# A change to a kernel

A Trainium2 kernel in Tile for eight cores. Each change is traced through the code before it is run; then its result is given, and at the end why.

## The inputs

From the reference program:

~~~python
kernel_name = 'mk_adj_resnorm_d4_adj_r2_f6f165'
~~~

The reference program's inputs, by name, type and shape, before any split over the cores:

~~~text
x: bfloat16 [4096, 128]
adj: bfloat16 [4096, 4096]
L0_gnn_W1: bfloat16 [128, 128]
L0_gnn_f1: bfloat16 [4096]
L0_gnn_W2: bfloat16 [128, 128]
L0_gnn_f2: bfloat16 [4096]
L1_gnn_beta: bfloat16 [1]
L2_gnn_W_msg: bfloat16 [128, 128]
L2_gnn_b_msg: bfloat16 [128]
L2_gnn_W_ih: bfloat16 [384, 128]
L2_gnn_W_hh: bfloat16 [384, 128]
L2_gnn_b_ih: bfloat16 [384]
L2_gnn_b_hh: bfloat16 [384]
L3_gnn_W_self: bfloat16 [128, 128]
L3_gnn_W_neigh: bfloat16 [128, 128]
~~~

## The kernel

This version passes the check below.

~~~python
import concourse.bass as bass
from concourse import mybir
from concourse.replica_groups import CoreAddress, get_dma_mask_from_physical, logical_to_physical_core_id
F32 = mybir.dt.float32
BF16 = mybir.dt.bfloat16
ALU = mybir.AluOpType
ACT = mybir.ActivationFunctionType
ENG = mybir.EngineType
ROWS = ("core_a", "core_b", "hbm")
GROUP = [list(range(8))]
EPS = 1e-5
EPS_N = 1e-7 * EPS / (128.0 + 1e-7)
CHUNKS = ((0, 1), (1, 1), (2, 2))
OUTS = ((0, 2), (2, 1), (3, 1))
def input_shard_spec():
    return {
        "adj": (ROWS, None),
        "L0_gnn_f1": (ROWS,),
        "L0_gnn_f2": (ROWS,),
    }
def kernel(tc, ins, outs):
    nc = tc.nc
    x, adj, out = ins["x"], ins["adj"], outs[0]
    V, S, T, G = nc.vector, nc.scalar, nc.tensor, nc.gpsimd
    with (
        tc.sbuf_pool(name="const", bufs=1) as const,
        tc.sbuf_pool(name="work", bufs=2) as work,
        tc.psum_pool(name="accp", bufs=1) as accp,
    ):
        ones = const.tile([128, 128], BF16, name="ones")
        V.memset(ones[:], 1.0)
        ident = const.tile([128, 128], BF16, name="ident")
        G.affine_select(out=ident[:], in_=ones[:], compare_op=ALU.is_equal, fill=0.0, base=0,
                        pattern=[[-1, 128]], channel_multiplier=1)
        epsc = const.tile([128, 1], F32, name="epsc")
        V.memset(epsc[:], EPS)
        mhalf = const.tile([128, 4], F32, name="mhalf")
        V.memset(mhalf[:], -0.5)
        adjn = const.tile([128, 8, 4, 512], BF16, name="adjn")
        xall = const.tile([128, 8, 4, 128], BF16, name="xall")
        adjv = adj[:, :].rearrange("(p t) (r c) -> p r t c", t=4, c=512)
        xv = x[:, :].rearrange("(r p t) d -> p r t d", p=128, t=4)
        w = {}
        def load_w(eng, *ks):
            for k in ks:
                w[k] = const.tile([128, 128], BF16, name=k)
                eng.dma_start(out=w[k][:], in_=ins[k][:, :])
        f1 = const.tile([128, 4], BF16, name="f1")
        def load_adj(r, a=0, b=4):
            nc.sync.dma_start(out=adjn[:, r, a:b, :], in_=adjv[:, r, a:b, :])
        def load_x(r):
            nc.sync.dma_start(out=xall[:, r, :, :], in_=xv[:, r, :, :])
        for r in range(8):
            if r == 6:
                nc.sync.dma_start(out=f1[:], in_=ins["L0_gnn_f1"][:].rearrange("(p t) -> p t", t=4))
                load_w(nc.sync, "L0_gnn_W1")
            if r == 7:
                load_x(7)
            load_adj(r, 0, 2)
            load_adj(r, 2, 4)
            if r < 7:
                load_x(r)
        load_w(nc.sync, "L0_gnn_W2")
        f2 = const.tile([128, 4], BF16, name="f2")
        nc.sync.dma_start(out=f2[:], in_=ins["L0_gnn_f2"][:].rearrange("(p t) -> p t", t=4))
        beta = const.tile([128, 1], BF16, name="beta")
        nc.sync.dma_start(out=beta[:], in_=ins["L1_gnn_beta"][:].unsqueeze(0).to_broadcast([128, 1]))
        for k in ("L2_gnn_W_ih", "L2_gnn_W_hh"):
            w[k] = const.tile([128, 3, 128], BF16, name=k)
            nc.sync.dma_start(out=w[k][:], in_=ins[k][:, :].rearrange("(g p) d -> p g d", p=128))
        load_w(nc.sync, "L2_gnn_W_msg", "L3_gnn_W_self", "L3_gnn_W_neigh")
        pid = nc.sync.partition_id()
        xloc = const.tile([128, 4, 128], BF16, name="xloc")
        nc.sync.dma_start(out=xloc[:], in_=x[bass.ds(pid * 512, 512), :].rearrange("(p t) d -> p t d", t=4))
        bmsg = const.tile([128, 1], BF16, name="bmsg")
        nc.sync.dma_start(out=bmsg[:], in_=ins["L2_gnn_b_msg"][:].rearrange("(p o) -> p o", o=1))
        bih = const.tile([128, 3], BF16, name="bih")
        nc.sync.dma_start(out=bih[:], in_=ins["L2_gnn_b_ih"][:].rearrange("(g p) -> p g", p=128))
        bhh = const.tile([128, 3], BF16, name="bhh")
        nc.sync.dma_start(out=bhh[:], in_=ins["L2_gnn_b_hh"][:].rearrange("(g p) -> p g", p=128))
        brow = const.tile([128, 384], BF16, name="brow")
        G.memset(brow[:], 0.0)
        nc.sync.dma_start(out=brow[0:1, :], in_=ins["L2_gnn_b_ih"][:].unsqueeze(0))
        nc.sync.dma_start(out=brow[1:2, :], in_=ins["L2_gnn_b_hh"][:].unsqueeze(0))
        AT = const.tile([128, 8, 4, 512], BF16, name="AT")
        ET = const.tile([128, 8, 4, 512], BF16, name="ET")
        sets = []
        for k in range(3):
            sets.append([const.tile([128, 8, n * 130], BF16, name="g%d_%d" % (k, c)) for c, (_, n) in enumerate(CHUNKS)])
        names = {"s1": 0, "xw2": 1, "s2": 0, "xn": 1, "x1": 2, "x2": 0, "x3": 1, "fin": 2}
        wid = {n: (130 if n in ("x1", "xw2") else 128) for n in names}
        chs = {n: (OUTS if n == "fin" else CHUNKS) for n in names}
        gfull = {n: [sets[s][c] for c in range(3)] for n, s in names.items()}
        gat = {n: [gfull[n][c][:, :, 0:chs[n][c][1] * wid[n]] for c in range(3)] for n in names if n != "fin"}
        mine = {n: [const.tile([128, chs[n][c][1], wid[n]], BF16, name="m_%s%d" % (n, c)) for c in range(3)] for n in names}
        for n in ("x2", "x3"):
            mine[n] = [mine[n][c][:] for c in range(2)] + [mine[n][2][:, k:k + 1, :] for k in range(2)]
            gat[n] = gat[n][:2] + [gfull[n][2][:, :, k * 128:(k + 1) * 128] for k in range(2)]
        gfull["fin"] = [sets[2][2], sets[0][2], sets[0][2]]
        gat["fin"] = [sets[2][2][:, :, 0:256], sets[0][2][:, :, 0:128], sets[0][2][:, :, 128:256]]
        fin_sems = [4 * list(names).index("fin") + c for c in range(3)]
        for c in range(3):
            V.memset(mine["x1"][c][:, :, 128:130], 1.0)
            V.memset(mine["xw2"][c][:, :, 128:130], 1.0)
        cc_cm = tc.collective(replica_groups=GROUP, shared_outs=[g[:] for s in sets for g in s], sems=4 * len(names))
        cc = cc_cm.__enter__()
        order = list(names)
        def gather(n, c):
            sem = cc.sems[order.index(n) * 4 + c]
            inc = cc.remote_dma_broadcast_einops(gat[n][c], mine[n][c][:, :, :].rearrange("p t d -> p (t d)"),
                                                 remote_sem=sem, repeat="R p f -> S p R f")
            cc.wait_inc(sem, inc, acquire=[gat[n][c]])
        def xj(n, c, r, tt):
            wd = wid[n]
            return gfull[n][c][:, r, tt * wd:(tt + 1) * wd]
        plan = []
        def at(t, fn, *a):
            plan.append((t, len(plan), fn, a))
        def chain(t, steps):
            for d, fn in steps:
                at(t, fn)
                t += d + 0.2
            return t
        def run():
            for t, _, fn, a in sorted(plan, key=lambda e: e[:2]):
                fn(*a)
        pools = {}
        def open_pool(key, **kw):
            cm = tc.psum_pool(name=key, **kw)
            pools[key] = (cm, cm.__enter__())
        def close_pool(key):
            pools.pop(key)[0].__exit__(None, None, None)
        def bank(shape, dt, name):
            return pools["pp"][1].tile(shape, dt, name=name, tag="pp")
        ms = tc.manual_schedule(engines={ENG.PE, ENG.DVE, ENG.Activation, ENG.Pool})
        ms.__enter__()
        open_pool("pp", bufs=4)
        wtmp = const.tile([128, 4], BF16, name="wtmp")
        S.activation(wtmp[:], ones[:, 0:4], ACT.Exp)
        pwarm = bank([128, 512], F32, "pwarm")
        for k in range(23):
            T.matmul(pwarm[:, 0:128], ones[:], ones[:], start=True, stop=True)
        acc1 = [accp.tile([128, n * 128], F32, name="a%d" % c, tag="a%d" % c) for c, (_, n) in enumerate(CHUNKS)]
        amx = const.tile([128, 4, 512], BF16, name="amx")
        def load_tr(r, h):
            if r == 7 and h == 1:
                for g in range(2):
                    pt = bank([128, 2, 256], BF16, "pt")
                    for t in range(2):
                        for q in range(2):
                            T.transpose(pt[:, q, t * 128:(t + 1) * 128], adjn[:, r, 2 * h + t, 2 * g + q:512:4], ident[:])
                    (V.tensor_copy if g else S.copy)(AT[:, r, 2 * g:2 * g + 2, 256:512], pt[:])
                return
            pt = bank([128, 4, 256], BF16, "pt")
            for t in range(2):
                for q in range(4):
                    T.transpose(pt[:, q, t * 128:(t + 1) * 128], adjn[:, r, 2 * h + t, q:512:4], ident[:])
            o = AT[:, r, :, h * 256:(h + 1) * 256]
            if h == 0:
                V.tensor_copy(o, pt[:])
            else:
                S.copy(o, pt[:])
        def load_max(r):
            if r == 1:
                V.tensor_tensor(amx[:], adjn[:, 0, :, :], adjn[:, 1, :, :], ALU.max)
            elif r > 1:
                V.tensor_tensor(amx[:], amx[:], adjn[:, r, :, :], ALU.max)
        def load_mm(r, gs):
            for g in gs:
                t0, nt = CHUNKS[g]
                for t in range(4):
                    T.matmul(acc1[g][:], xall[:, r, t, :], AT[:, r, t, t0 * 128:(t0 + nt) * 128],
                             start=(r == 0 and t == 0), stop=(r == 7 and t == 3))
        load_tr(0, 0)
        load_tr(0, 1)
        for r in range(1, 7):
            load_tr(r, 0)
            load_tr(r, 1)
            load_max(r)
            load_mm(r - 1, (0, 1, 2))
        load_tr(7, 0)
        load_max(7)
        load_mm(6, (0, 1))
        T1 = 20.0
        MM = 0.066
        def proj_chain(n, wt, c, accs, relu, scale):
            t0, nt = CHUNKS[c]
            h = {}
            def a():
                h["y"] = work.tile([128, nt * 128], BF16, name="yT%d" % c)
                if relu:
                    V.tensor_scalar(h["y"][:], accs[c][:], 0.0, None, ALU.max)
                elif c < 2:
                    S.copy(h["y"][:], accs[c][:])
                else:
                    V.tensor_copy(h["y"][:], accs[c][:])
            def b():
                h["p"] = bank([128, nt, 128], F32, "ps")
                for k in range(nt):
                    T.matmul(h["p"][:, k, :], h["y"][:, k * 128:(k + 1) * 128], wt[:], start=True, stop=True)
            def d():
                if scale is None:
                    V.tensor_copy(mine[n][c][:, :, 0:128], h["p"][:])
                else:
                    V.tensor_tensor(mine[n][c][:, :, 0:128], h["p"][:],
                                    scale[:, t0:t0 + nt].unsqueeze(2).to_broadcast([128, nt, 128]), ALU.mult)
                gather(n, c)
            return [(0.26, a), (0.1, b), (0.26, d)]
        at(T1, load_mm, 7, (0,))
        at(T1 + 0.26, load_mm, 7, (1,))
        at(T1 + 0.52, load_mm, 6, (2,))
        at(T1 + 1.04, load_tr, 7, 1)
        at(T1 + 2.1, load_mm, 7, (2,))
        for c, off in enumerate((0.45, 0.75, 2.8)):
            chain(T1 + off, proj_chain("s1", w["L0_gnn_W1"], c, acc1, False, f1))
        def stage(n, natural, T0, posts, width=128, seeded=None, gaps=(0, 0), planned=False, extra=(0,) * 4, fine=False):
            accs = []
            gs = [(t * 128, 128) for t in range(4)] if natural else [(t0 * 128, k * 128) for t0, k in CHUNKS]
            def mm(g, c, r, tt, st, sp):
                if not accs:
                    accs.extend(accp.tile([128, width if natural else wd_], F32, name="a%d" % q, tag="a%d" % q)
                                for q, (_, wd_) in enumerate(gs))
                if seeded and st:
                    seeded(g, accs)
                a = AT[:, r, CHUNKS[c][0] + tt, gs[g][0]:gs[g][0] + gs[g][1]]
                st = st and not seeded
                if natural:
                    T.matmul(accs[g][:], a, gfull[n][c][:, r, tt * wid[n]:tt * wid[n] + width], start=st, stop=sp)
                else:
                    T.matmul(accs[g][:], xj(n, c, r, tt), a, start=st, stop=sp)
            t = T0
            done = []
            parts = [(0, (0,)), (1, (0,))] + ([(2, (0,)), (2, (1,))] if fine else [(2, (0, 1))])
            for p, (c, tts) in enumerate(parts):
                if p:
                    t += gaps[p - 1]
                for g in range(len(gs)):
                    for tt in tts:
                        for r in range(8):
                            at(t, mm, g, c, r, tt, p == 0 and r == 0, p == len(parts) - 1 and tt == 1 and r == 7)
                            t += gs[g][1] / 128 * MM * ((1, 1.5, 1.9)[g] if fine and not natural and p == 3 else 1)
                    if p == len(parts) - 1:
                        t += extra[g]
                        done.append(t)
            for k, td in enumerate(done):
                (put if planned else chain)(td + (0.0 if planned else 0.2), posts(k, accs))
            return t
        def warm(t0, t1, every, pool, tag):
            h = {}
            def go():
                if not h:
                    h["t"] = pool().tile([128, 128], F32, name="wm", tag=tag)
                T.matmul(h["t"][:], ones[:], ones[:], start=True, stop=True)
            t = t0
            while t < t1:
                at(t, go)
                t += every
        am = const.tile([128, 4], BF16, name="am")
        amrow = const.tile([128, 512], BF16, name="amrow")
        bwrow = const.tile([128, 512], BF16, name="bwrow")
        bw = const.tile([128, 4], BF16, name="bw")
        hold = {}
        def spread(key, src, dst):
            def a():
                d = work.tile([128, 4, 128], BF16, name="dg")
                V.tensor_tensor(d[:], ident[:].unsqueeze(1).to_broadcast([128, 4, 128]),
                                src[:].unsqueeze(2).to_broadcast([128, 4, 128]), ALU.mult)
                hold[key] = d
            def b():
                hold[key, 1] = bank([128, 512], F32, "pr")
                T.matmul(hold[key, 1][:], ones[:], hold[key][:].rearrange("p t d -> p (t d)"), start=True, stop=True)
            def c():
                V.tensor_copy(dst[:], hold[key, 1][:])
            return [(0.4, a), (0.5, b), (0.4, c)]
        def rm1():
            V.tensor_tensor(amx[:, :, 0:256], amx[:, :, 0:256], amx[:, :, 256:512], ALU.max)
            V.tensor_tensor(amx[:, :, 0:128], amx[:, :, 0:128], amx[:, :, 128:256], ALU.max)
            V.tensor_reduce(am[:], amx[:, :, 0:128], mybir.AxisListType.X, ALU.max)
        f2f = const.tile([128, 4], F32, name="f2f")
        def bw1():
            V.tensor_copy(f2f[:], f2[:])
            c2 = work.tile([128, 4], F32, name="c2")
            V.tensor_scalar(c2[:], am[:], 1.0, 1e9, ALU.subtract, ALU.mult)
            V.tensor_tensor(c2[:], c2[:], c2[:], ALU.mult)
            b2 = work.tile([128, 3], F32, name="b2")
            V.tensor_copy(b2[:, 0:1], beta[:])
            V.tensor_scalar(b2[:, 1:2], beta[:], b2[:, 0:1], float(2.0 ** 50), ALU.mult, ALU.mult)
            V.tensor_scalar(b2[:, 2:3], beta[:], 1.0 / (128.0 + 1e-7), None, ALU.mult)
            V.tensor_scalar(bw[:], c2[:], b2[:, 1:2], b2[:, 2:3], ALU.is_lt, ALU.mult)
        difs = {}
        def f_dif(r, h, eng):
            d = work.tile([128, 2, 512], BF16, name="dif", bufs=4)
            eng.tensor_tensor(d[:], AT[:, r, 2 * h:2 * h + 2, :], amrow[:].unsqueeze(1).to_broadcast([128, 2, 512]), ALU.subtract)
            difs[r, h] = d
        def f_exp(r, h):
            S.activation(ET[:, r, 2 * h:2 * h + 2, :], difs[r, h][:], ACT.Exp, scale=1e9)
        todo = [(r, h) for h in range(2) for r in range(8)]
        def exps(t, k, eng=V):
            for q in range(k):
                if todo:
                    rh = todo.pop(0)
                    at(t, f_dif, *rh, eng)
                    t += 0.65 if eng is V else 1.9
                    at(t + 0.15, f_exp, *rh)
        wT = const.tile([128, 7, 128], BF16, name="wT")
        bmsgf = const.tile([128, 1], F32, name="bmsgf")
        bin_ = const.tile([128, 1], F32, name="bin_")
        bhn = const.tile([128, 1], F32, name="bhn")
        cen = const.tile([128, 128], BF16, name="cen")
        wsi = const.tile([128, 2, 128], BF16, name="wsi")
        w3h = const.tile([128, 384], BF16, name="w3h")
        w15 = const.tile([128, 384], BF16, name="w15")
        def gc1():
            pw = bank([128, 8, 128], BF16, "pw")
            T.transpose(pw[:, 0, :], w["L2_gnn_W_msg"][:], ident[:])
            for g in range(3):
                T.transpose(pw[:, 1 + g, :], w["L2_gnn_W_ih"][:, g, :], ident[:])
                T.transpose(pw[:, 4 + g, :], w["L2_gnn_W_hh"][:, g, :], ident[:])
            hold["pw"] = pw
        def gc1v():
            V.tensor_copy(wT[:], hold["pw"][:, 0:7, :])
            V.tensor_scalar(cen[:], ident[:], 1.0 / 128.0, None, ALU.subtract)
            V.tensor_copy(wsi[:, 0, :], w["L3_gnn_W_neigh"][:])
            V.tensor_tensor(wsi[:, 1, :], w["L3_gnn_W_self"][:], ident[:], ALU.add)
        def gc2():
            pc = bank([128, 3, 128], F32, "pc")
            T.matmul(pc[:, 0, :], cen[:], ident[:], start=True, stop=True)
            T.matmul(pc[:, 1, :], cen[:], wsi[:, 0, :], start=True, stop=True)
            T.matmul(pc[:, 2, :], cen[:], wsi[:, 1, :], start=True, stop=True)
            V.tensor_scalar(w3h[:], pc[:].rearrange("p a b -> p (a b)"), 0.5, None, ALU.mult)
            V.tensor_scalar(w15[:], pc[:].rearrange("p a b -> p (a b)"), 1.5, None, ALU.mult)
            V.tensor_copy(bmsgf[:], bmsg[:])
            V.tensor_copy(bin_[:], bih[:, 2:3])
            V.tensor_scalar(bhn[:], bhh[:, 2:3], 0.5, None, ALU.mult)
        rdeg = const.tile([128, 4], F32, name="rdeg")
        T2 = T1 + 3.5
        at(T1 + 3.2, gc1)
        at(T1 + 3.8, rm1)
        chain(T1 + 5.5, spread("am", am, amrow))
        exps(T2 + 3.9, 1, G)
        exps(T2 + 4.1, 2)
        T3 = stage("s1", False, T2, lambda c, accs: proj_chain("xw2", w["L0_gnn_W2"], c, accs, True, None))
        exps(T2 + 7.6, 1)
        def post3(t, accs):
            c = min(t, 2)
            def a():
                V.tensor_scalar(mine["s2"][c][:, t - CHUNKS[c][0], :], accs[t][:, 0:128], f2f[:, t:t + 1], None, ALU.mult)
                if t != 2:
                    gather("s2", c)
            def b():
                V.tensor_scalar(rdeg[:, t:t + 1], accs[t][:, 128:129], 1.0, None, ALU.max)
            return [(0.3, a), (0.1, b)]
        at(T3 + 1.2, bw1)
        exps(T3 + 1.6, 2, G)
        exps(T3 + 2.1, 2)
        at(T3 + 3.4, gc1v)
        at(T3 + 4.2, gc2)
        T4 = stage("xw2", True, T3, post3, width=129)
        for q in range(3):
            exps(T4 - 2.8 + 1.06 * q, 1)
        chain(T4 + 0.5, spread("bw", bw, bwrow))
        exps(T4 + 0.9, 1, G)
        at(T4 + 1.0, lambda: V.reciprocal(rdeg[:], rdeg[:]))
        exps(T4 + 2.0, 5)
        qT = const.tile([128, 512], BF16, name="qT")
        def bn(z, key):
            hold[key, "st"] = work.tile([128, 6], F32, name="st", bufs=6)
            V.bn_stats(hold[key, "st"][:], z)
        def aggr(key):
            hold[key] = work.tile([128, 2], F32, name="mv", bufs=8)
            V.bn_aggr(hold[key][:], hold[key, "st"][:])
        def add_eps(o, key, eps):
            V.tensor_scalar(o, hold[key][:, 1:2], float(eps), None, ALU.add)
        def pow_(key, k):
            hold[key, "rs"] = work.tile([128, k], F32, name="rs%d" % k, bufs=6)
            G.tensor_tensor(hold[key, "rs"][:], hold[key, "ve"][:], mhalf[:, 0:k], ALU.pow)
        def ve(key, k):
            hold[key, "ve"] = work.tile([128, k], F32, name="ve%d" % k, bufs=6)
        def norm(o, z, key, r):
            V.tensor_scalar(o, z, hold[key][:, 0:1], r, ALU.subtract, ALU.mult)
        def put(t, steps):
            for o, fn in steps:
                at(t + o, fn)
        def post4(t, accs):
            c = min(t, 2)
            k = t - CHUNKS[c][0]
            key = ("4", t)
            pair = ("4p", c)
            sl = slice(t * 128, (t + 1) * 128)
            h = {}
            def b():
                aggr(key)
                ve(key, 1)
                add_eps(hold[key, "ve"][:], key, EPS_N)
                if t != 3:
                    ve(pair, 1 if t < 2 else 2)
                add_eps(hold[pair, "ve"][:, max(t - 2, 0):max(t - 1, 1)], key, EPS)
            def d():
                h["xn"] = work.tile([128, 128], BF16, name="xn")
                norm(h["xn"][:], accs[t][:], key, hold[key, "rs"][:])
            def e():
                if t < 2:
                    h["pt"] = bank([128, 128], BF16, "ptq")
                else:
                    h["pt"] = accp.tile([128, 128], BF16, name="ptq%d" % t, tag="a%d" % (t - 2))
                T.transpose(h["pt"][:], h["xn"][:], ident[:])
            def f():
                (S.copy if t < 2 else V.tensor_copy)(mine["xn"][c][:, k, :], h["pt"][:])
                if t != 2:
                    gather("xn", c)
            def g():
                V.tensor_tensor(qT[:, sl], h["pt"][:], bwrow[:, sl], ALU.mult)
            def i():
                norm(mine["x1"][c][:, k, 0:128], accs[t][:], key, hold[pair, "rs"][:, max(t - 2, 0):max(t - 1, 1)])
                if t != 2:
                    gather("x1", c)
            o = 1.06 * (t - 3)
            steps = [(o + 0.2, lambda: bn(accs[t][:], key)), (o + 0.53, b), (o + 0.95, lambda: pow_(key, 1)), (o + 1.65, d),
                     (o + 2.12, e), (o + 2.4, f), (o + 2.45, g), ((-0.45, 1.3, 3.9, 4.2)[t], i)]
            if t != 2:
                steps.append(((-1.65, 0.45, 0, 2.95)[t], lambda: pow_(pair, 2 if t == 3 else 1)))
            return [(a - o, fn) for a, fn in steps]
        T5 = stage("s2", True, T4, post4, planned=True,
                   seeded=lambda g, accs: T.matmul(accs[g][:], ident[:], xloc[:, g, :], start=True, stop=False))
        att_cm = tc.sbuf_pool(name="att", bufs=3)
        def open_att():
            close_pool("pp")
            open_pool("sps", bufs=2, reuse_waits="tile")
            pools["att"] = (att_cm, att_cm.__enter__())
        oacc = []
        def open_o():
            oacc.extend(accp.tile([128, 129], F32, name="o%d" % t, tag="a%d" % t) for t in range(4))
        units = []
        for half in range(2):
            for c in range(2):
                for r in (0, 4):
                    units.append((half * 256, 2, [(c, r + q, 0) for q in range(4)]))
            if half == 0:
                for r in (0, 2, 4, 6):
                    units.append((0, 2, [(2, r + q // 2, q % 2) for q in range(4)]))
        for t in (2, 3):
            for r in (0, 4):
                units.append((t * 128, 1, [(2, r + q // 2, q % 2) for q in range(8)]))
        nu = len(units)
        Ps = {}
        def scores(k):
            i0, nt, bl = units[k]
            sp = pools["sps"][1].tile([128, len(bl), nt * 128], F32, name="sp", tag="sp")
            for q, (c, r, tt) in enumerate(bl):
                T.matmul(sp[:, q, :], xj("xn", c, r, tt), qT[:, i0:i0 + nt * 128], start=True, stop=True)
            e = pools["att"][1].tile([128, len(bl), nt * 128], BF16, name="e")
            S.activation(e[:], sp[:], ACT.Exp)
            Ps[k] = e
        def mask(k):
            i0, nt, bl = units[k]
            e = Ps[k]
            P = pools["att"][1].tile([128, len(bl), nt * 128], BF16, name="P")
            c, r, _ = bl[0]
            if c < 2:
                V.tensor_tensor(P[:], e[:], ET[:, r:r + 4, c, i0:i0 + nt * 128], ALU.mult)
            else:
                V.tensor_tensor(P[:].rearrange("p (a b) i -> p a b i", b=2), e[:].rearrange("p (a b) i -> p a b i", b=2),
                                ET[:, r:r + len(bl) // 2, 2:4, i0:i0 + nt * 128], ALU.mult)
            Ps[k] = P
        first = [True] * 4
        def pv_mm(k):
            i0, nt, bl = units[k]
            for t in range(i0 // 128, i0 // 128 + nt):
                lastu = max(q for q in range(nu) if units[q][0] <= t * 128 < units[q][0] + units[q][1] * 128)
                o = t * 128 - i0
                for q, (c, r, tt) in enumerate(bl):
                    T.matmul(oacc[t][:], Ps[k][:, q, o:o + 128], gfull["x1"][c][:, r, tt * 130:tt * 130 + 129],
                             start=first[t], stop=(k == lastu and q == len(bl) - 1))
                    first[t] = False
        TA = T5 + 1.0
        UN = 1.06
        tk = lambda k: TA + UN * k
        at(TA - 0.1, open_att)
        at(tk(2) + 0.35, open_o)
        for k in range(nu):
            at(tk(k), scores, k)
            at(tk(k) + (1.75 if k < nu - 1 else 1.45), mask, k)
            at(tk(k) + 2.52, pv_mm, k)
        T6 = tk(nu - 1) + 3.05
        x2T = const.tile([128, 512], BF16, name="x2T")
        def post5(T0, ts, slack=0.0):
            n = len(ts)
            key = ("5", ts[0])
            zs = {}
            def a(t):
                zs[t] = work.tile([128, 128], F32, name="z", bufs=4)
                zs[t, 1] = work.tile([128, 1], F32, name="rz", bufs=4)
                V.reciprocal(zs[t, 1][:], oacc[t][:, 128:129])
            def b(t):
                c = min(t, 2)
                V.scalar_tensor_tensor(zs[t][:], oacc[t][:, 0:128], zs[t, 1][:], mine["x1"][c][:, t - CHUNKS[c][0], 0:128], ALU.mult, ALU.add)
            def d(k):
                if k == 0:
                    ve(key, n)
                add_eps(hold[key, "ve"][:, k:k + 1], ("5", ts[k], 1), EPS)
            def e(k):
                t = ts[k]
                zs[t, 2] = work.tile([128, 128], BF16, name="x2n", bufs=3)
                norm(zs[t, 2][:], zs[t][:], ("5", t, 1), hold[key, "rs"][:, k:k + 1])
            def scratch(t, dt, name):
                if t < 2:
                    return accp.tile([128, 128], dt, name="%s%d" % (name, t), tag="a%d" % t)
                return bank([128, 128], dt, name)
            def f(t):
                zs[t, 3] = scratch(t, BF16, "pt")
                T.transpose(zs[t, 3][:], zs[t, 2][:], ident[:])
            def g(t):
                V.tensor_copy(x2T[:, t * 128:(t + 1) * 128], zs[t, 3][:])
            def i(t):
                zs[t, 4] = scratch(t, F32, "px")
                T.matmul(zs[t, 4][:], x2T[:, t * 128:(t + 1) * 128], wT[:, 0, :], start=True, stop=True)
            def j(t):
                V.tensor_copy(mine["x2"][t][:, 0, :], zs[t, 4][:])
                gather("x2", t)
            for k, t in enumerate(ts):
                at(T0 + 0.08 * k, a, t)
                at(T0 + 0.25 + 0.3 * k, b, t)
                at(T0 + 0.65 + 0.3 * k, lambda t: bn(zs[t][:], ("5", t, 1)), t)
                at(T0 + 1.0 + 0.3 * k, lambda t: aggr(("5", t, 1)), t)
                at(T0 + 1.2 + 0.3 * k, d, k)
                o = T0 + 2.3 + 0.3 * k + slack
                for q, (dt_, fn) in enumerate(((0, e), (0.45, f), (0.75, g), (1.1, i), (1.4, j))):
                    at(o + dt_, fn, k if q == 0 else t)
            at(T0 + 1.45 + 0.3 * (n - 1), pow_, key, n)
        post5(tk(7) + 3.2, (0, 1), 1.0)
        post5(tk(13) + 3.55, (2,))
        post5(tk(15) + 3.2, (3,))
        def close_att():
            close_pool("sps")
            open_pool("pp", bufs=4, reuse_waits="tile")
        at(T6, close_att)
        hn = const.tile([128, 512], BF16, name="hn")
        def prep6(t):
            sl = slice(t * 128, (t + 1) * 128)
            h = {}
            def a():
                h["ph"] = bank([128, 128], F32, "ph")
                T.matmul(h["ph"][:], wT[:, 6, :], x2T[:, sl], start=True, stop=True)
            def b():
                S.activation(hn[:, sl], h["ph"][:], ACT.Identity, scale=0.5, bias=bhn[:])
            return [(0, a), (0.3, b)]
        for t, o in enumerate((0.5, 0.8, 3.5, 5.5)):
            put(T6 + o, prep6(t))
        s3 = const.tile([128, 4, 128], F32, name="s3")
        def post6(c, accs):
            steps = []
            for k in range(CHUNKS[c][1]):
                steps += gru(CHUNKS[c][0] + k, accs, c, k, (0, 0.3, 0, 1.0)[CHUNKS[c][0] + k])
            return steps
        def gru(t, accs, c, k, lag):
            sl = slice(t * 128, (t + 1) * 128)
            h = {}
            def wt(key, dt):
                h[key] = work.tile([128, 128], dt, name=key, bufs=3)
                return h[key]
            def relu():
                S.activation(wt("msg", BF16)[:], accs[c][:, k * 128:(k + 1) * 128], ACT.Relu, bias=bmsgf[:])
            def pre():
                h["p"] = accp.tile([128, 3, 128], F32, name="gates%d" % t, tag="a%d" % (3, 0, 1, 2)[t])
                h["z3"] = bank([128, 384], F32, "z3")
                T.matmul(h["z3"][:], x2T[:, sl], w15[:], start=True, stop=False)
                for g in range(2):
                    T.matmul(h["p"][:, g, :], wT[:, 4 + g, :], x2T[:, sl], start=(g == 0), stop=False)
                    T.matmul(h["p"][:, g, :], brow[:, g * 128:(g + 1) * 128], ones[:], start=False, stop=False)
            def rz():
                for g in range(2):
                    T.matmul(h["p"][:, g, :], wT[:, 1 + g, :], h["msg"][:], start=False, stop=(g == 1))
            def trz():
                h["trz"] = work.tile([128, 2, 128], BF16, name="trz", bufs=3)
                S.activation(h["trz"][:], h["p"][:, 0:2, :], ACT.Tanh, scale=0.5)
            def v():
                V.tensor_tensor(wt("v", BF16)[:], h["trz"][:, 0, :], hn[:, sl], ALU.mult)
            def pv():
                T.matmul(h["p"][:, 2, :], wT[:, 3, :], h["msg"][:], start=True, stop=False)
                T.matmul(h["p"][:, 2, :], ident[:], hn[:, sl], start=False, stop=False)
                T.matmul(h["p"][:, 2, :], ident[:], h["v"][:], start=False, stop=True)
            def ozg():
                G.tensor_tensor(wt("u", BF16)[:], h["trz"][:, 1, :], x2T[:, sl], ALU.mult)
                G.tensor_scalar(wt("oz", BF16)[:], h["trz"][:, 1, :], -1.0, 1.0, ALU.mult, ALU.add)
            def nt():
                S.activation(wt("nT", BF16)[:], h["p"][:, 2, :], ACT.Tanh, bias=bin_[:])
            def z3g():
                T.matmul(h["z3"][:], h["u"][:], w3h[:], start=False, stop=False)
            def et():
                V.tensor_tensor(wt("eT", BF16)[:], h["oz"][:], h["nT"][:], ALU.mult)
            def z3e():
                T.matmul(h["z3"][:], h["eT"][:], w3h[:], start=False, stop=True)
            def var():
                bn(h["z3"][:, 0:128], ("6", t))
            def var2():
                aggr(("6", t))
                ve(("6", t), 1)
                add_eps(hold[("6", t), "ve"][:], ("6", t), EPS)
            def x3():
                V.tensor_scalar(mine["x3"][t][:, 0, :], h["z3"][:, 128:256], hold[("6", t), "rs"][:], None, ALU.mult)
                gather("x3", t)
            def st():
                S.activation(s3[:, t, :], h["z3"][:, 256:384], ACT.Copy, scale=hold[("6", t), "rs"][:])
            o = (0.2, 0.25, 0.9, 1.25, 1.65, 1.95, 1.7, 2.2, 2.35, 2.7, 2.95, 3.4, 3.75, 4.2, 4.8, 5.0)
            fns = (relu, pre, rz, trz, v, pv, ozg, nt, z3g, et, z3e, var, var2, lambda: pow_(("6", t), 1), x3, st)
            return [(a + (lag if q else 0), fn) for q, (a, fn) in enumerate(zip(o, fns))]
        T7 = stage("x2", False, T6, post6, gaps=(0, 0, 0.3), planned=True, fine=True)
        outv = out[:, :].rearrange("(r p t) d -> p r t d", p=128, t=4)
        def post7(t, accs):
            c = max(t - 1, 0)
            key = ("7", t)
            h = {}
            def a():
                h["z"] = work.tile([128, 128], F32, name="z", bufs=4)
                V.scalar_tensor_tensor(h["z"][:], accs[t][:], rdeg[:, t:t + 1], s3[:, t, :], ALU.mult, ALU.add)
            def d():
                h["sd"] = work.tile([128, 1], F32, name="sd", bufs=4)
                S.activation(h["sd"][:], hold[key][:, 1:2], ACT.Sqrt, bias=epsc[:])
            def e():
                V.reciprocal(h["sd"][:], h["sd"][:])
            def f():
                norm(mine["fin"][c][:, t - OUTS[c][0], :], h["z"][:], key, h["sd"][:])
            return [(0.2, a), (0.6, lambda: bn(h["z"][:], key)), (0.95, lambda: aggr(key)), (1.2, d), (1.6, e), (1.8, f)]
        at(T7 + 7.5, lambda: S.activation(wtmp[:], ones[:, 0:4], ACT.Sqrt))
        warm(T7 + 0.1, T7 + 3.6, 0.13, lambda: accp, "a3")
        stage("x3", True, T7 + 3.6, post7, gaps=(0, 0), planned=True)
        print('PLAN', T2, T3, T4, T5, TA, T6, T7)
        run()
        for arm in tc.SwitchCoreId([ENG.Pool], n=512):
            rank = arm.logical % 8
            phys = [logical_to_physical_core_id(arm.logical - rank + r, arm.node_id_4) for r in range(8)]
            masks = [get_dma_mask_from_physical(p, phys[0]) for p in phys]
            first = CoreAddress.from_physical(phys[0])
            for c in range(3):
                sem = cc.sems[fin_sems[c]]
                cc.remote_dma(gat["fin"][c][:, rank, :], mine["fin"][c][:, :, :].rearrange("p t d -> p (t d)"), remote_sem=sem,
                              pid=first.pnc, routing_id=first.rid, dma_engine_mask=masks[rank])
                if rank == 0:
                    cc.wait_inc(sem, sum(m.bit_count() for m in masks), acquire=[gat["fin"][c]])
        for c in range(2):
            nc.sync.dma_start(out=outv[:, :, 2 * c:2 * c + 2, :],
                              in_=gfull["fin"][c][:, :, 0:256].rearrange("p r (t d) -> p r t d", d=128))
        ms.__exit__(None, None, None)
        pools["att"][0].__exit__(None, None, None)
        cc_cm.__exit__(None, None, None)
        close_pool("pp")
~~~

## The check

Each version is built for the chip and then run in the instruction-level simulator with its race detector on. The run must end, and the outputs must be finite and agree with the reference within bounds. A version can fail by a data race, a semaphore race, a deadlock, NaN or inf, wrong values, a read of memory that it has not written, or a refusal by the build. The simulator fills memory that was never written with NaN and refuses most reads of bytes that still belong to an earlier tile. Tile gives a tile its slot at its first write; tiles of one tag take their slots in the order in which the code first writes them, while other ready work may be reordered; a deadlock over slots is found when the kernel is built. The race detector takes semaphore waits and drains, with what follows from them, as order. Queue order serves between TensorE's matmuls and transposes, except in the row-tile case below; on another engine it does not order a compute instruction's write after an earlier compute instruction's read, whatever the distance. It also counts as data races, when nothing orders them, two engines on one PSUM bank and 32-partition quadrant, reads included; two matmuls from different row tiles of one tiling mode into one bank and quadrant; and two Pool instructions in which different Q7 cores both read or both write the same 16 partitions, the cores being counted from each operand's start partition. A wait on an engine's compute instruction covers its earlier compute instructions. Most reads of SBUF or PSUM bytes last written under another tensor's name are refused, padding included.

## Change 1, to the kernel above

~~~diff
--- before.py
+++ after.py
@@ -124,6 +124,19 @@
         def run():
             for t, _, fn, a in sorted(plan, key=lambda e: e[:2]):
                 fn(*a)
+        def greedy(t0, ops):
+            end, free, left = {}, {}, dict(ops)
+            while left:
+                cand = []
+                for n, (prio, eng, dur, deps, fn) in left.items():
+                    if all(d in end for d in deps):
+                        s = max([free.get(eng, t0), t0] + [end[d] + (0.13 if ops[d][1] == eng else 0.2) * (eng != "PE" or ops[d][1] != eng) for d in deps])
+                        cand.append((s, prio, n))
+                s, _, n = min(cand)
+                _, eng, dur, _, fn = left.pop(n)
+                at(s, fn)
+                end[n] = free[eng] = s + dur
+            return end
         pools = {}
         def open_pool(key, **kw):
             cm = tc.psum_pool(name=key, **kw)
@@ -213,7 +226,7 @@
         at(T1 + 2.1, load_mm, 7, (2,))
         for c, off in enumerate((0.45, 0.75, 2.8)):
             chain(T1 + off, proj_chain("s1", w["L0_gnn_W1"], c, acc1, False, f1))
-        def stage(n, natural, T0, posts, width=128, seeded=None, gaps=(0, 0), planned=False, extra=(0,) * 4, fine=False):
+        def stage(n, natural, T0, posts, width=128, seeded=None, gaps=(0, 0), planned=False, extra=(0,) * 4, fine=False, tail=None):
             accs = []
             gs = [(t * 128, 128) for t in range(4)] if natural else [(t0 * 128, k * 128) for t0, k in CHUNKS]
             def mm(g, c, r, tt, st, sp):
@@ -234,11 +247,13 @@
             for p, (c, tts) in enumerate(parts):
                 if p:
                     t += gaps[p - 1]
+                if tail and p == 3:
+                    return tail(t, lambda g, r: mm(g, 2, r, 1, False, r == 7), accs)
                 for g in range(len(gs)):
                     for tt in tts:
                         for r in range(8):
                             at(t, mm, g, c, r, tt, p == 0 and r == 0, p == len(parts) - 1 and tt == 1 and r == 7)
-                            t += gs[g][1] / 128 * MM * ((1, 1.5, 1.9)[g] if fine and not natural and p == 3 else 1)
+                            t += gs[g][1] / 128 * MM
                     if p == len(parts) - 1:
                         t += extra[g]
                         done.append(t)
@@ -547,12 +562,17 @@
         for t, o in enumerate((0.5, 0.8, 3.5, 5.5)):
             put(T6 + o, prep6(t))
         s3 = const.tile([128, 4, 128], F32, name="s3")
-        def post6(c, accs):
-            steps = []
-            for k in range(CHUNKS[c][1]):
-                steps += gru(CHUNKS[c][0] + k, accs, c, k, (0, 0.3, 0, 1.0)[CHUNKS[c][0] + k])
-            return steps
-        def gru(t, accs, c, k, lag):
+        def tail6(T0, mm, accs):
+            ops = {}
+            for g, d in enumerate((MM, MM, 2 * MM)):
+                for r in range(0, 8, 2):
+                    ops["mm", g, r] = (g - 4, "PE", 2 * d, [("mm", g, r - 2)] if r else [], lambda g=g, r=r: (mm(g, r), mm(g, r + 1)))
+            for t in range(4):
+                c = min(t, 2)
+                for n, (eng, d, deps, fn) in gru(t, accs, c, t - c).items():
+                    ops[n, t] = (t, eng, d, [k if isinstance(k, tuple) else (k, t) for k in deps], fn)
+            return greedy(T0, ops)
+        def gru(t, accs, c, k):
             sl = slice(t * 128, (t + 1) * 128)
             h = {}
             def wt(key, dt):
@@ -601,10 +621,26 @@
                 gather("x3", t)
             def st():
                 S.activation(s3[:, t, :], h["z3"][:, 256:384], ACT.Copy, scale=hold[("6", t), "rs"][:])
-            o = (0.2, 0.25, 0.9, 1.25, 1.65, 1.95, 1.7, 2.2, 2.35, 2.7, 2.95, 3.4, 3.75, 4.2, 4.8, 5.0)
-            fns = (relu, pre, rz, trz, v, pv, ozg, nt, z3g, et, z3e, var, var2, lambda: pow_(("6", t), 1), x3, st)
-            return [(a + (lag if q else 0), fn) for q, (a, fn) in enumerate(zip(o, fns))]
-        T7 = stage("x2", False, T6, post6, gaps=(0, 0, 0.3), planned=True, fine=True)
+            return {
+                "relu": ("ACT", 0.25, [("mm", c, 6)], relu),
+                "pre": ("PE", 0.46, ([("relu", t - 1)] if t else []) + ([("relu", 3)] if t == 3 else []), pre),
+                "rz": ("PE", 0.13, ["relu", "pre"], rz),
+                "trz": ("ACT", 0.27, ["rz"], trz),
+                "v": ("DVE", 0.13, ["trz"], v),
+                "ozg": ("POOL", 0.64, ["trz"], ozg),
+                "pv": ("PE", 0.2, ["v", "trz"], pv),
+                "nt": ("ACT", 0.25, ["pv"], nt),
+                "z3g": ("PE", 0.2, ["ozg"], z3g),
+                "et": ("DVE", 0.13, ["ozg", "nt"], et),
+                "z3e": ("PE", 0.2, ["et", "z3g"], z3e),
+                "var": ("DVE", 0.2, ["z3e"], var),
+                "var2": ("DVE", 0.4, ["var"], var2),
+                "pow": ("POOL", 0.5, ["var2"], lambda: pow_(("6", t), 1)),
+                "x3": ("DVE", 0.26, ["pow"], x3),
+                "st": ("ACT", 0.25, ["x3"], st),
+            }
+        E6 = stage("x2", False, T6, None, gaps=(0, 0, 0.3), fine=True, tail=tail6)
+        T7 = E6["x3", 0] + 1.4
         outv = out[:, :].rearrange("(r p t) d -> p r t d", p=128, t=4)
         def post7(t, accs):
             c = max(t - 1, 0)
@@ -621,10 +657,10 @@
             def f():
                 norm(mine["fin"][c][:, t - OUTS[c][0], :], h["z"][:], key, h["sd"][:])
             return [(0.2, a), (0.6, lambda: bn(h["z"][:], key)), (0.95, lambda: aggr(key)), (1.2, d), (1.6, e), (1.8, f)]
-        at(T7 + 7.5, lambda: S.activation(wtmp[:], ones[:, 0:4], ACT.Sqrt))
-        warm(T7 + 0.1, T7 + 3.6, 0.13, lambda: accp, "a3")
-        stage("x3", True, T7 + 3.6, post7, gaps=(0, 0), planned=True)
-        print('PLAN', T2, T3, T4, T5, TA, T6, T7)
+        at(E6["st", 3] + 0.1, lambda: S.activation(wtmp[:], ones[:, 0:4], ACT.Sqrt))
+        warm(E6["pre", 3] + 0.05, T7, 0.13, lambda: accp, "a3")
+        stage("x3", True, T7, post7, gaps=(0, 0), planned=True)
+        print('PLAN', T6, T7, E6)
         run()
         for arm in tc.SwitchCoreId([ENG.Pool], n=512):
             rank = arm.logical % 8
~~~

### Trace

1. The hunks in order.
 - `greedy(t0, ops)` is new. It is a list scheduler that places each op at a start time with `at(s, fn)` and returns end times. It touches no memory itself.
 - `stage` gains `tail`. For p == 3 it returns `tail(t, lambda g, r: mm(g, 2, r, 1, False, r == 7), accs)`. The factors 1, 1.5, 1.9 on p == 3 disappear.
 - `post6` becomes `tail6`, which turns 12 matmul pairs and four `gru` dicts into ops.
 - `gru` loses `lag` and returns durations and dependencies. Buffers: tags msg, v, trz, u, oz, nT, eT (bufs=3), gates in a3, a0, a1, a2, and z3 in pp.
 - `T7`, the Sqrt table touch, the warm-up interval on tag a3 and the x3 start now come from `E6`.

2. Is `greedy` sound as Python? `ops[d][1]` is the engine, because each tuple is (prio, eng, dur, deps, fn). String dependencies become `(k, t)`, and `("mm", c, 6)` stays a tuple. Ties on (s, prio) compare tuples whose first elements are strings, and two ops of one prio differ in name or in an integer. It runs, and per-engine starts never decrease.

3. Do the tail matmuls cover the right operands? `mm(g, r), mm(g, r + 1)` with r = 0, 2, 4, 6 gives r = 0..7 for c = 2, tt = 1. `stop` is set at r == 7 and `start` is False, as p > 0 needs. The relu dependency `("mm", c, 6)` is the pair holding r = 6 and 7, so every accumulation precedes its read.

4. The greedy order by hand, time zero at tail start. All mm pairs tie with `pre` on PE and win on prio (-4, -3, -2).
 - PE: g0 0–0.528, g1 0.528–1.056, g2 1.056–2.112.
 - ACT: relu0 0.728–0.978 and relu1 1.256–1.506. Both relu2 and relu3 wait for `("mm", 2, 6)` at 2.112 + 0.2, giving relu2 2.312–2.562 and relu3 2.562–2.812.
 - PE: pre0 2.112–2.572, rz0 2.572–2.702, pre1 2.702–3.162, rz1 3.162–3.292, pre2 3.292–3.752.
 - ACT: trz0 needs rz0, so it goes at 2.902–3.172. DVE: v0 3.372–3.502. Pool: ozg0 3.372–4.012.
 - PE: pv0 3.752–3.952, rz2 3.952–4.082, pre3 4.082–4.542. ACT: nt0 4.152–4.402.
 So the ACT order is relu0, relu1, relu2, relu3, trz0, and so on.

5. Do the accp tags cycle safely? gates1 takes a0 at 2.702, after relu0. gates2 takes a1 at 3.292, after relu1. gates3 takes a2 at 4.082, after relu2 and relu3. The warm tile first writes a3 at 4.542 + 0.05 = 4.592. The last gates0 access is nt0, written at 4.152, so the warm tile comes later on every queue. These tags close on `"pre": (... [("relu", t - 1)] ... [("relu", 3)] ...)`.

6. pp has four slots, and z3 is written by pre0 to pre3. The earlier tenants end with ph3 at T6 + 5.5, read by `S.activation(hn...)` at T6 + 5.8. The tail starts at T6 + 6.336 + 0.3 = T6 + 6.636. Every previous tenant therefore has its last reader earlier in the order.

7. Do the work tags with bufs=3 hold for four values of t? `wt` uses `work.tile([128, 128], dt, name=key, bufs=3)`, so "msg" has three slots. The first writes are relu0, relu1, relu2, relu3, and the fourth needs the slot of msg0. The readers of msg0 are rz0 (`T.matmul(h["p"][:, g, :], wT[:, 1 + g, :], h["msg"][:], ...)`) and pv0 (`T.matmul(h["p"][:, 2, :], wT[:, 3, :], h["msg"][:], ...)`).
 The release of msg0 thus waits for pv0 at 3.752, while relu3 is written at 2.562.
 pv0's first matmul, the one that reads msg0, writes the bank of `h["p"]` that trz0 reads, and trz0 is an ACT instruction written at 2.902, behind relu3 on the same engine. The cycle is relu3 → release of msg0 → pv0's first matmul → trz0 → relu3.

8. Can the ACT queue step around relu3? The section lies inside `tc.manual_schedule(engines={ENG.PE, ENG.DVE, ENG.Activation, ENG.Pool})`, whose name and the hand-timed plan indicate the written order is kept on ACT. The Trainium skill's PSUM page says the ScalarE queue is strict FIFO, so the chip cannot pass trz0 ahead either. The builder's treatment of that order is not printed.
 In the earlier timing g1 and g2 were stretched: g2 ended at 0.528 + 0.792 + 2.006 = 3.326, so relu3 stood at 3.526. pv0 stood at 0.528 + 1.95 = 2.478, before it. The removed factors kept the fourth msg behind pv0. No dependency in the new dict replaces them: `"relu": ("ACT", 0.25, [("mm", c, 6)], relu)` names only the matmul.

9. The other bufs=3 tags: trz3 is written at about 5.99, after v0, ozg0 and pv0. v3 is near 6.52, after pv0 at 3.752. u and oz of t = 3 are near 6.82, after z3g0 (4.542) and et0 (4.602). nT3 is near 7.25 and eT3 follows it, both after z3e0 at 4.942. Only msg overtakes its readers.

10. x3 stage: x3_0 runs at 7.052–7.312, so T7 = 8.712. pv3 stands at 6.852 and nt3 near 7.25, ahead of the stage's first writes to a0..a2. Chunk 1 is read from T7 + 2.112 and chunk 2 from T7 + 4.224. x3_1, x3_2 and x3_3 follow pow ops on Pool after ozg3 ends at 7.462, so they fall well before those reads. Nothing new arises there.

11. Weighing: every dependency named in the dict is right, and the PSUM tags close. The fourth msg tile needs a slot whose last reader lies downstream of an instruction behind it on ACT. With the written order kept this is certain and independent of timing, and a slot deadlock is found at build. The forecast is a deadlock; the remaining doubt is whether the builder moves trz0 ahead of relu3.

Verdict before the run: it deadlocks (chance of passing: 9 in 100).

### Result

The version deadlocked.

~~~text
concourse.bass_interp.DeadlockException: Deadlock detected!
Tile msg_1647 (needed by I-1648, InstActivation from kernel.py::582) is waiting for a slot of tag 'msg' (without tag= or offset=, a tile's tag is its name) of pool 'work' (bufs=3); all of that tag's slots are held by msg_1622, msg_1630, msg_1645.
If the tiles on a line above must be live at the same time, raise bufs= for their tag or give some of them another tag.
Core 0, ins I-1659, InstActivation from kernel.py::595 deadlocked waiting for instruction I-1648, InstActivation from kernel.py::582 to start in instruction I-1659
Core 0, ins I-1670, InstTensorTensor from kernel.py::603 deadlocked waiting for instruction I-1659, InstActivation from kernel.py::595 to complete in instruction I-1670
Core 0, ins I-1672, InstTensorScalarPtr from kernel.py::604 deadlocked waiting for instruction I-1659, InstActivation from kernel.py::595 to complete in instruction I-1672
Core 0, ins I-1672, InstTensorScalarPtr from kernel.py::604 deadlocked waiting for instruction I-1670, InstTensorTensor from kernel.py::603 to start in instruction I-1672
Core 0, ins I-1674, InstTensorTensor from kernel.py::597 deadlocked waiting for instruction I-1659, InstActivation from kernel.py::595 to complete in instruction I-1674
Core 0, ins I-1676, InstActivation from kernel.py::595 deadlocked waiting for instruction I-1659, InstActivation from kernel.py::595 to start in instruction I-1676
Core 0, ins I-1677, InstMatmult from kernel.py::599 deadlocked waiting for instruction I-1659, InstActivation from kernel.py::595 to complete in instruction I-1677
Core 0, ins I-1678, InstMatmult from kernel.py::600 deadlocked waiting for instruction I-1659, InstActivation from kernel.py::595 to complete in instruction I-1678
Core 0, ins I-1678, InstMatmult from kernel.py::600 deadlocked waiting for instruction I-1677, InstMatmult from kernel.py::599 to start in instruction I-1678
Core 0, ins I-1679, InstMatmult from kernel.py::601 dea
~~~

## Trying a fix

Step 7 found it: msg_1647 is relu3's tile (I-1648, line 582); msg_1622, msg_1630 and msg_1645 hold all three slots; I-1659 (line 595) is trz0, and I-1677 (line 599) is pv0's read. A fourth slot in `wt` cuts the cycle without moving an instruction.

~~~diff
--- before.py
+++ after.py
@@ -577,5 +577,5 @@
             h = {}
             def wt(key, dt):
-                h[key] = work.tile([128, 128], dt, name=key, bufs=3)
+                h[key] = work.tile([128, 128], dt, name=key, bufs=4)
                 return h[key]
             def relu():
~~~

Four `msg` tiles now fit four slots, so relu3 waits for no release. Six tags grow by 256 bytes per partition each, 1536 in all, against an estimated total of about 192 KiB. The one tag left at three slots here, `trz`, first needs reuse near 5.99, after v0 and ozg0 at 3.372. Warm and x3 accumulators reuse banks after their last readers. The doubt left is a hidden race or slot wait in the new order. Chance of passing: 87 in 100.

The patched version passed the check.

The pass confirms that a fourth slot removes the deadlock, and the check found no second fault in this order; the patched version was not run on a chip. The patch cures the fault and adds no order. It gives up 1536 bytes per partition. By step 9 only the 256 for `msg` were needed, though a fourth slot for `msg` alone was not run. An untried place to mend is the fourth relu's dependencies, where `("pv", 0)` would put it behind msg0's last reader.

## Why change 1 failed

The deciding rule is that a tile's first write waits for a slot, and that the written order is kept on Activation. The three slots stand in `bufs=3`, and the kept order is borne out by the message. Before the change the same three slots sufficed because relu3 stood at 3.526, after trz0 at 1.778 on Activation and after pv0 at 2.478. The stretch of g1 and g2 was not what kept the cycle open: with the old offsets and no stretch relu3 would stand at 2.312, before pv0 but still behind trz0 on Activation. What moved trz0 behind relu3 is the priority in `greedy`, which places all the tail matmuls before pre0, and so rz0 at 2.572 and trz0 at 2.902.

On a chip. The build stops while the instructions are being ordered, so no program exists and nothing reaches a chip.

The trace in hindsight. The forecast was right, and step 7 decided it. The times on which it rests hold on a recount: relu3 2.562, trz0 2.902 and pv0 3.752, and in the old plan relu3 at 3.526 against pv0 at 2.478. Step 8 took the Activation order from a name, `manual_schedule`, and said that the builder's treatment was not printed. The line in which trz0 waits for relu3 "to start" settles that doubt. Steps 5, 6, 9 and 10 judged the other tags and reads, which the first run ended too early to test. The patched version keeps that plan and passes, in line with them, though with four slots it no longer tests step 9's three for v, u, oz, nT and eT.

To carry over. When hand offsets are replaced by a scheduler that knows only data dependencies, count the first writes of each tag against its `bufs`. Then check that no reader of the old tile waits, through its data or through the kept order of any engine, for the write that reuses the slot.
